# A change to a kernel

A Trainium2 kernel in raw Bass. Each change is traced through the code before it is run; then its result is given, and at the end why.

## The reference

~~~python
import numpy as np
import jax
import jax.numpy as jnp
def _softmax(x, axis=-1):
    return jax.nn.softmax(x, axis=axis)
def _gelu(x):
    return jax.nn.gelu(x, approximate=True)
def _silu(x):
    return jax.nn.silu(x)
def _sigmoid(x):
    return jax.nn.sigmoid(x)
def _layernorm(x, axis=-1, eps=1e-05):
    m = jnp.mean(x, axis=axis, keepdims=True)
    v = jnp.var(x, axis=axis, keepdims=True)
    return (x - m) / jnp.sqrt(v + eps)
def _scatter_add(tgt, idx, src, axis=0):
    return tgt.at[idx].add(src)
def _segment_sum(src, seg, n):
    return jax.ops.segment_sum(src, seg, n)
kernel_name = 'mk_gnn_preln_d1_gnn_r32_fc3a4d'
def setup_inputs(seed: int=0):
    np.random.seed(seed)
    _w = jnp.asarray
    def _rec_inputs():
        import jax
        import jax.numpy as jnp
        _gk = jax.random.key(seed)
        x = -0.0003713 + 1 * jax.random.normal(jax.random.fold_in(_gk, 1), (50000, 256), jnp.float32)
        src = jax.random.randint(jax.random.fold_in(_gk, 2), (25000,), 0, 50000, jnp.int32)
        dst = jax.random.randint(jax.random.fold_in(_gk, 3), (25000,), 0, 50000, jnp.int32)
        _o = jnp.argsort(dst, stable=True)
        src = src[_o]
        dst = dst[_o]
        edge_attr_64 = 0.000189758 + 1.00013 * jax.random.normal(jax.random.fold_in(_gk, 11), (25000, 64), jnp.float32)
        return (x, src, dst, edge_attr_64)
    x, src, dst, edge_attr_64 = _rec_inputs()
    def _L0_gnn_setup():
        import jax, jax.numpy as jnp
        import numpy as np
        N_NODES = 50000
        N_EDGES = 25000
        NODE_DIM = 256
        EDGE_DIM = 64
        HIDDEN = 512
        OUT_DIM = 256
        key = jax.random.key(seed)
        ks = jax.random.split(key, 6)
        node_features = jax.random.normal(ks[0], (N_NODES, NODE_DIM), dtype=jnp.float32)
        edge_index = jax.random.randint(ks[1], (2, N_EDGES), 0, N_NODES, dtype=jnp.int64)
        edge_features = jax.random.normal(ks[2], (N_EDGES, EDGE_DIM), dtype=jnp.float32)
        in_dim = EDGE_DIM + NODE_DIM
        W1 = jax.random.normal(ks[3], (in_dim, HIDDEN), dtype=jnp.float32) * (1.0 / np.sqrt(in_dim))
        b1 = jnp.zeros((HIDDEN,), dtype=jnp.float32)
        W2 = jax.random.normal(ks[4], (HIDDEN, OUT_DIM), dtype=jnp.float32) * (1.0 / np.sqrt(HIDDEN))
        b2 = jnp.zeros((OUT_DIM,), dtype=jnp.float32)
        return {'node_features': node_features, 'edge_index': edge_index, 'edge_features': edge_features, 'W1': W1, 'b1': b1, 'W2': W2, 'b2': b2}
    _L0_gnn_all = _L0_gnn_setup()
    _L0_gnn_in = {k: v for k, v in _L0_gnn_all.items() if k in ('W1', 'b1', 'W2', 'b2')}
    del _L0_gnn_all
    return {'x': x, 'src': src, 'dst': dst, 'edge_attr_64': edge_attr_64, 'L0_gnn_W1': _L0_gnn_in['W1'], 'L0_gnn_b1': _L0_gnn_in['b1'], 'L0_gnn_W2': _L0_gnn_in['W2'], 'L0_gnn_b2': _L0_gnn_in['b2']}
def reference(x, src, dst, edge_attr_64, L0_gnn_W1, L0_gnn_b1, L0_gnn_W2, L0_gnn_b2):
    import jax
    import jax.numpy as jnp
    def _L0_gnn_ref(node_features, edge_index, edge_features, W1, b1, W2, b2):
        import jax, jax.numpy as jnp
        import numpy as np
        N_NODES = 50000
        N_EDGES = 25000
        NODE_DIM = 256
        EDGE_DIM = 64
        HIDDEN = 512
        OUT_DIM = 256
        tgt = edge_index[1]
        agg = jax.ops.segment_sum(edge_features, tgt, num_segments=N_NODES)
        counts = jax.ops.segment_sum(jnp.ones((edge_features.shape[0],), edge_features.dtype), tgt, num_segments=N_NODES)
        agg = agg / jnp.maximum(counts, 1.0)[:, None]
        combined = jnp.concatenate([agg, node_features], axis=1)
        h = jax.nn.relu(combined @ W1 + b1)
        out = h @ W2 + b2
        return out
    edge_index = jnp.stack([src, dst])
    h = jnp.maximum(_layernorm(x, axis=-1), 0.0)
    x = x + _L0_gnn_ref(h, edge_index, edge_attr_64, L0_gnn_W1, L0_gnn_b1, L0_gnn_W2, L0_gnn_b2)
    return x
_drawn_inputs = setup_inputs
def setup_inputs(seed=0):
    import zlib
    import numpy as np
    out = dict(_drawn_inputs(seed))
    spreads = {'L0_gnn_b1': (0.0, 0.1), 'L0_gnn_b2': (0.0, 0.1)}
    factors = {}
    for name, (base, spread) in spreads.items():
        noise = np.random.default_rng([zlib.crc32(name.encode()), seed]).standard_normal(out[name].shape)
        drawn = base * np.exp(spread * noise) if base else spread * noise
        out[name] = jnp.asarray(drawn.astype(out[name].dtype))
    for name, factor in factors.items():
        out[name] = (out[name] * factor).astype(out[name].dtype)
    return out
~~~

## The kernel

This version passes the check below. Parts that the changes do not touch are left out, as marked.

~~~python
from contextlib import ExitStack
import concourse.bass as bass
from concourse import mybir
ALU = mybir.AluOpType
ACT = mybir.ActivationFunctionType
AX_X = mybir.AxisListType.X
F32 = mybir.dt.float32
F32R = mybir.dt.float32r
BF16 = mybir.dt.bfloat16
I32 = mybir.dt.int32
U32 = mybir.dt.uint32
P = 128
SUB = 4
TILE = SUB * P
EPS = 1e-5
def past(eng, sem, value):
    if not isinstance(value, int) or value > 0:
        eng.wait_ge(sem, value)
def build(nc, x, src, dst, edge_attr, w1, b1, w2, b2, out):
    N, D = x.shape
    E, DE = edge_attr.shape
    H = w1.shape[1]
    CD, CH = D // P, H // P
    assert w1.shape[0] == DE + D and w2.shape == (H, D) and 2 * DE == P and CD == 2 and CH == 4
    TILES = -(-N // TILE)
    LAST = N - TILE
    NEW = (TILES - 1) * TILE - LAST
    assert TILES % 2 == 0 and N % TILE
    EP, GR = 125, 10
    ER_ = E // EP
    GP = ER_ // GR
    assert EP * GP * GR == E
    KS = SUB + 1
    CAP = E - P
    SLOTS = E // EP
    NQ = 16
    BLOCKS = N // (EP * NQ)
    assert BLOCKS * EP * NQ == N
    with ExitStack() as ctx:
        def sb(name, shape, dt=F32):
            return ctx.enter_context(nc.sbuf_tensor(name, shape, dt))
        def ps(name, shape, dt=F32):
            return ctx.enter_context(nc.psum_tensor(name, shape, dt))
        def sem(name):
            return ctx.enter_context(nc.semaphore(name))
        ident = sb("ident", [P, P])
# ... lines 47 to 55 left out
        w1_raw = sb("w1_raw", [P, CD, H])
# ... lines 57 to 59 left out
        w1_hi = sb("w1_hi", [P, CD, H], F32R)
        w1_lo = sb("w1_lo", [P, CD, H], F32R)
        wa_hi = sb("wa_hi", [P, H], F32R)
        wb_lo = sb("wb_lo", [P, H], F32R)
# ... lines 64 to 80 left out
        X = [sb(f"X{b}", [P, SUB, D]) for b in range(2)]
        XB = [sb(f"XB{b}", [P, SUB, D]) for b in range(2)]
        O = [sb(f"O{b}", [P, SUB, D]) for b in range(2)]
        HN = [sb(f"HN{b}", [P, SUB, D]) for b in range(2)]
        stats = [sb(f"stats{b}", [P, SUB, 6]) for b in range(2)]
        mv = [sb(f"mv{b}", [P, SUB, 2]) for b in range(2)]
        veps = [sb(f"veps{b}", [P, SUB]) for b in range(2)]
        negm = [sb(f"negm{b}", [P, SUB]) for b in range(2)]
        rstd = [sb(f"rstd{b}", [P, SUB]) for b in range(2)]
        shift = [sb(f"shift{b}", [P, SUB]) for b in range(2)]
        ER = [sb(f"ER{b}", [P, SUB, DE]) for b in range(2)]
        DW = [sb(f"DW{b}", [P, SUB], I32) for b in range(2)]
        rel = [sb(f"rel{b}", [P, SUB]) for b in range(2)]
        ES = [sb(f"ES{b}", [P, SUB, 3 * DE + 2], BF16) for b in range(2)]
        EL = [sb(f"EL{b}", [P, SUB, DE]) for b in range(2)]
        OH = [sb(f"OH{b}", [P, SUB, P], BF16) for b in range(2)]
        cnt = sb("cnt", [P, SUB])
        rcp = sb("rcp", [P, SUB])
        SS = sb("SS", [P, SUB, 3 * DE + 1])
        ml = sb("ml", [P, SUB, DE])
        sums = sb("sums", [P, SUB, DE])
        AG = sb("AG", [P, SUB, DE])
        HT_hi = sb("HT_hi", [P, CD, TILE], F32R)
        HT_lo = sb("HT_lo", [P, CD, TILE], F32R)
        QA = sb("QA", [P, TILE], F32R)
        QB = sb("QB", [P, TILE], F32R)
        H1_hi = sb("H1_hi", [P, CH, TILE], F32R)
        H1_lo = sb("H1_lo", [P, CH, TILE], F32R)
        g_dst = sb("g_dst", [EP, 1], I32)
        g_dstf = sb("g_dstf", [EP, 1])
# ... lines 111 to 124 left out
        g_sums_dram = nc.dram_tensor("g_sums_dram", (N + EP, DE + 1), F32).ap()
        g_means_dram = nc.dram_tensor("g_means_dram", (N, DE), F32).ap()
        g_ids_dram = nc.dram_tensor("g_ids_dram", (N, 1), I32).ap()
        PH = [ps(f"PH{c}", [P, TILE]) for c in range(CD)]
        PA = ps("PA", [P, TILE])
        PS = ps("PS", [P, 2, 256])
        P1 = [ps(f"P1{i}", [P, TILE]) for i in range(2)]
        P2 = [ps(f"P2{i}", [P, 2 * D]) for i in range(2)]
        def bank(t, m):
            return (P1 + P2)[m] if isinstance(t, int) and t == 0 else P1[m % 2]
        def out_bank(j):
            return (P2 + P1)[j]
        def pairs(a):
            return PA[a * DE:(a + 1) * DE, 0:2 * P].rearrange("f (q n) -> f q n", q=2)
        def halves(to, p, a):
            return to[p:p + DE, :].rearrange("f (q a n) -> f q a n", q=2, a=2)[:, :, a, :]
        s_const = sem("s_const")
        s_w = [sem(f"s_w{i}") for i in range(4)]
        s_b2 = sem("s_b2")
        s_zero = sem("s_zero")
# ... lines 145 to 161 left out
        s_ln = sem("s_ln")
# ... lines 163 to 171 left out
        s_rcp = sem("s_rcp")
        s_hl = sem("s_hl")
        s_agg = sem("s_agg")
        s_th = sem("s_th")
        s_ta = sem("s_ta")
        s_hhi = sem("s_hhi")
        s_hlo = sem("s_hlo")
        s_qhi = sem("s_qhi")
        s_qlo = sem("s_qlo")
        s_l1 = sem("s_l1")
        s_1hi = sem("s_1hi")
        s_1lo = sem("s_1lo")
        s_l2 = sem("s_l2")
        s_half = sem("s_half")
        s_fin = sem("s_fin")
        s_out = [sem(f"s_out{b}") for b in range(2)]
        s_gz = sem("s_gz")
# ... lines 189 to 199 left out
        s_gid = sem("s_gid")
        s_gst = sem("s_gst")
        block = ctx.enter_context(nc.Block())
        @block.sync
        def _(sp):
            def load_x(t, b):
                past(sp, s_ln, SUB * (t - 1))
                past(sp, s_xb, t - 1)
                past(sp, s_elo, t - 1)
                past(sp, s_rel, t - 1)
                first = LAST if isinstance(t, int) and t == TILES - 1 else t * TILE
                rows = x[first:first + TILE, :] if isinstance(t, int) else x[bass.ds(first, TILE), :]
                sp.dma_start(X[b][:], rows.rearrange("(j p) d -> p j d", p=P)).then_inc(s_x[b], 16)
            flag = []
            def load_windows(t, b):
                where = [start_i[0:1, t + k * TILES:t + k * TILES + 1] if isinstance(t, int)
                         else start_i[0:1, bass.ds(t + k * TILES, 1)] for k in range(SUB)]
                with sp.If(flag[0] == 0):
                    for k in range(SUB):
                        s = sp.value_load(where[k], min_val=0, max_val=CAP)
                        sp.dma_start(ER[b][:, k, :], edge_attr[bass.ds(s, P), :]).then_inc(s_win[b], 16)
                        sp.dma_start(DW[b][:, k:k + 1],
                                     dst[bass.ds(s, P)].rearrange("(p o) -> p o", o=1)).then_inc(s_win[b], 16)
                with sp.Else():
                    for k in range(SUB):
                        s = sp.value_load(where[k], min_val=0, max_val=N - P)
                        sp.dma_start(ER[b][:, k, :], g_means_dram[bass.ds(s, P), :]).then_inc(s_win[b], 16)
                        sp.dma_start(DW[b][:, k:k + 1], g_ids_dram[bass.ds(s, P), :]).then_inc(s_win[b], 16)
            def store(t, b):
                sp.wait_ge(s_fin, SUB * t + SUB)
                if isinstance(t, int) and t == TILES - 1:
                    j, p = NEW // P, NEW % P
                    rows = out[N - TILE + NEW:N - TILE + (j + 1) * P, :]
                    sp.dma_start(rows, O[b][p:P, j, :]).then_inc(s_out[b], 16)
                    sp.dma_start(out[N - TILE + (j + 1) * P:N, :].rearrange("(j p) d -> p j d", p=P),
                                 O[b][:, j + 1:SUB, :]).then_inc(s_out[b], 16)
                else:
                    rows = out[t * TILE:(t + 1) * TILE, :] if isinstance(t, int) else out[bass.ds(t * TILE, TILE), :]
                    sp.dma_start(rows.rearrange("(j p) d -> p j d", p=P), O[b][:]).then_inc(s_out[b], 16)
            sp.dma_start(dst_a[:], dst.rearrange("(p r) -> p r", p=EP)).then_inc(s_dst, 16)
# ... lines 240 to 251 left out
                sp.wait_ge(s_gst, 1)
            load_windows(0, 0)
            load_windows(1, 1)
            load_x(2, 0)
            load_windows(2, 0)
            for t in range(2):
                load_x(t + 3, (t + 3) % 2)
                load_windows(t + 3, (t + 3) % 2)
                store(t, t % 2)
            with sp.Fori(1, TILES // 2 - 2) as i:
                for h in range(2):
                    load_x(2 * i + (h + 3), (h + 3) % 2)
                    load_windows(2 * i + (h + 3), (h + 3) % 2)
                    store(2 * i + h, h)
            for t in range(TILES - 4, TILES):
                if t + 3 < TILES:
                    load_x(t + 3, (t + 3) % 2)
                    load_windows(t + 3, (t + 3) % 2)
                store(t, t % 2)
            sp.wait_ge(s_out[0], 16 * (TILES // 2))
            sp.wait_ge(s_out[1], 16 * (TILES // 2 + 1))
        @block.gpsimd
        def _(pool):
            pool.memset(dst_b[:], 1 << 20).then_inc(s_zero, 1)
            pool.memset(b1_raw[:], 0.0).then_inc(s_zero, 1)
            pool.iota(thresholds[:], pattern=[[P, KS], [TILE, TILES]], base=0, channel_multiplier=0,
                      allow_small_or_imprecise_dtypes=True).then_inc(s_zero, 1)
            pool.wait_ge(s_zero, 3)
            pool.iota(thresholds[:, :, TILES - 1:TILES], pattern=[[P, KS], [0, 1]], base=LAST, channel_multiplier=0,
                      allow_small_or_imprecise_dtypes=True).then_inc(s_const, 1)
            pool.memset(ones_bf[:], 1.0).then_inc(s_const, 1)
            pool.memset(ones_f[:], 1.0).then_inc(s_const, 1)
            pool.iota(iota_row[:], pattern=[[1, P]], base=0, channel_multiplier=0,
                      allow_small_or_imprecise_dtypes=True).then_inc(s_const, 1)
            pool.iota(iota_bf[:], pattern=[[1, P]], base=0, channel_multiplier=0,
                      allow_small_or_imprecise_dtypes=True).then_inc(s_const, 1)
            pool.iota(part_id[:], pattern=[[0, 1]], base=0, channel_multiplier=1,
                      allow_small_or_imprecise_dtypes=True).then_inc(s_const, 1)
            pool.memset(half[:], -0.5).then_inc(s_const, 1)
            pool.memset(eps[:], EPS).then_inc(s_const, 1)
            pool.iota(base[:], pattern=[[TILE, TILES], [P, SUB]], base=0, channel_multiplier=0,
                      allow_small_or_imprecise_dtypes=True).then_inc(s_const, 1)
            pool.wait_ge(s_const, 9)
            pool.iota(base[:, TILES - 1, :], pattern=[[P, SUB]], base=LAST, channel_multiplier=0,
                      allow_small_or_imprecise_dtypes=True).then_inc(s_const, 1)
            for b in range(2):
                pool.memset(ES[b][:, :, 3 * DE:], 1.0).then_inc(s_const, 1)
            pool.wait_ge(s_const, 12)
            pool.memset(QB[DE:P, :].bitcast(F32), 1.0).then_inc(s_const, 1)
            pool.wait_ge(s_const, 13)
            pool.memset(ident[:], 0.0).then_inc(s_const, 1)
            pool.wait_ge(s_const, 14)
            pool.affine_select(out=ident[:], in_=ident[:], compare_op=ALU.not_equal, fill=1.0, base=0,
                               pattern=[[-1, P]], channel_multiplier=1).then_inc(s_const, 1)
            def norm(t, b):
                pool.wait_ge(s_mv, SUB * t + SUB)
                past(pool, s_ln, SUB * (t - 1))
                pool.tensor_tensor(veps[b][:], mv[b][:, :, 1], eps[:], ALU.add).then_inc(s_pool, 1)
                pool.tensor_scalar(negm[b][:], mv[b][:, :, 0], -1.0, None, ALU.mult).then_inc(s_pool, 1)
                pool.wait_ge(s_pool, 3 * t + 2)
                pool.tensor_tensor(rstd[b][:], veps[b][:], half[:], ALU.pow).then_inc(s_pool, 1)
                pool.wait_ge(s_pool, 3 * t + 3)
                pool.tensor_tensor(shift[b][:], negm[b][:], rstd[b][:], ALU.mult).then_inc(s_norm, 1)
            def edges_left(t, b):
                pool.wait_ge(s_ehi, t + 1)
                pool.tensor_tensor(EL[b][:], ER[b][:], ES[b][:, :, 0:DE], ALU.subtract).then_inc(s_el, 1)
            def edges_low(t, b):
                pool.wait_ge(s_emid, t + 1)
                pool.tensor_tensor(ES[b][:, :, 2 * DE:3 * DE], EL[b][:], ES[b][:, :, DE:2 * DE],
                                   ALU.subtract).then_inc(s_elo, 1)
            def residual_in(t, b):
                past(pool, s_fin, SUB * (t - 1))
                pool.wait_ge(s_x[b], 16 * (t // 2 + 1) if isinstance(t, int) else 8 * t + (16 - 8 * b))
                pool.tensor_tensor(XB[b][:], X[b][:], b2_row[:].unsqueeze(1).to_broadcast([P, SUB, D]),
                                   ALU.add).then_inc(s_xb, 1)
            def means(t):
                pool.wait_ge(s_sc, 2 * t + 2)
                pool.tensor_tensor(ml[:], SS[:, :, DE:2 * DE], SS[:, :, 2 * DE:3 * DE], ALU.add).then_inc(s_hl, 1)
                pool.wait_ge(s_hl, 2 * t + 1)
                pool.tensor_tensor(sums[:], SS[:, :, 0:DE], ml[:], ALU.add).then_inc(s_hl, 1)
                pool.wait_ge(s_hl, 2 * t + 2)
                pool.wait_ge(s_rcp, t + 1)
                past(pool, s_ta, t)
                pool.tensor_tensor(AG[:], sums[:], rcp[:].unsqueeze(2).to_broadcast([P, SUB, DE]),
                                   ALU.mult).then_inc(s_agg, 1)
            pool.wait_ge(s_whi, 1)
            pool.tensor_tensor(w1_lo[:], w1_raw[:], w1_hi[:], ALU.subtract).then_inc(s_wlo, 1)
            pool.wait_ge(s_whi, 5)
            pool.tensor_tensor(w2_both[:, :, 1, :], w2_raw[:], w2_both[:, :, 0, :], ALU.subtract).then_inc(s_wlo, 1)
            for t in range(2):
                norm(t, t)
# ... lines 343 to 406 left out
        @block.scalar
        def _(act):
            act.dma_start(b2_row[:], b2.rearrange("(o d) -> o d", o=1).to_broadcast([P, D])).then_inc(s_b2, 16)
            act.dma_start(w1_raw[:], w1[DE:DE + D, :].rearrange("(c p) h -> p c h", p=P)).then_inc(s_w[0], 16)
            for a in range(2):
                act.dma_start(wa_raw[a * DE:(a + 1) * DE, :], w1[0:DE, :]).then_inc(s_w[1], 16)
            act.wait_ge(s_zero, 3)
            for p in (64, 96):
                act.dma_start(b1_raw[p:p + 1, :], b1.rearrange("(o h) -> o h", o=1)).then_inc(s_w[2], 16)
            for a in range(2):
                act.dma_start(w2_raw[:, 2 * a:2 * a + 2, :],
                              w2[2 * a * P:2 * (a + 1) * P, :].rearrange("(c p) d -> p c d", p=P)).then_inc(s_w[3], 16)
            def layernorm(t, b):
                past(act, s_th, 2 * (t - 1))
                act.wait_ge(s_norm, t + 1)
                for j in range(SUB):
                    act.activation(HN[b][:, j, :], X[b][:, j, :], ACT.Relu, bias=shift[b][:, j:j + 1],
                                   scale=rstd[b][:, j:j + 1]).then_inc(s_ln, 1)
            def edges_high(t, b):
                act.wait_ge(s_win[b], 128 * (t // 2 + 1) if isinstance(t, int) else 64 * t + (128 - 64 * b))
                past(act, s_sum, 2 * (t - 1))
                act.activation(ES[b][:, :, 0:DE], ER[b][:], ACT.Copy).then_inc(s_ehi, 1)
            def edges_middle(t, b):
                act.wait_ge(s_el, t + 1)
                act.activation(ES[b][:, :, DE:2 * DE], EL[b][:], ACT.Copy).then_inc(s_emid, 1)
            def transposed_high(t):
                past(act, s_l1, CH * t)
                for c in range(CD):
                    act.wait_ge(s_th, 2 * t + c + 1)
                    act.activation(HT_hi[:, c, :], PH[c][:], ACT.Copy).then_inc(s_hhi, 1)
            def means_high(t):
                past(act, s_l1, CH * t)
                act.wait_ge(s_ta, t + 1)
                for a in range(2):
                    act.activation(halves(QB, 0, a), pairs(a), ACT.Copy).then_inc(s_qhi, 1)
                act.wait_ge(s_qhi, 3 * t + 2)
                act.activation(QA[0:DE, :], QB[0:DE, :], ACT.Copy).then_inc(s_qhi, 1)
            def sums_out(t, q):
                act.wait_ge(s_sum, 2 * t + q + 1)
                past(act, s_agg, t)
                act.activation(SS[:, 2 * q:2 * q + 2, :], PS[:, :, 0:3 * DE + 1], ACT.Copy).then_inc(s_sc, 1)
            def hidden_high(t, later=True):
                for m in range(CH):
                    act.wait_ge(s_l1, CH * t + m + 1)
                    if m == 0:
                        past(act, s_l2, SUB * t)
                    act.activation(H1_hi[:, m, :], bank(t, m)[:], ACT.Relu).then_inc(s_1hi, 1)
                    if m < 2 and later:
                        sums_out(t + 1, m)
            act.wait_ge(s_w[0], 16)
            act.activation(w1_hi[:], w1_raw[:], ACT.Copy).then_inc(s_whi, 1)
            act.wait_ge(s_w[1], 32)
            act.activation(wa_hi[:], wa_raw[:], ACT.Copy).then_inc(s_whi, 1)
            act.wait_ge(s_w[2], 32)
            act.activation(b1_hi[DE:P, :], b1_raw[DE:P, :], ACT.Copy).then_inc(s_whi, 1)
            act.activation(wb_lo[64:96, :], b1_raw[64:96, :], ACT.Copy).then_inc(s_whi, 1)
            act.wait_ge(s_w[3], 32)
            act.activation(w2_both[:, :, 0, :], w2_raw[:], ACT.Copy).then_inc(s_whi, 1)
            layernorm(0, 0)
            transposed_high(0)
            layernorm(1, 1)
            edges_high(0, 0)
            edges_middle(0, 0)
            sums_out(0, 0)
# ... lines 471 to 494 left out
        def _(dve):
            def stat(t, b, js):
                if js[0] == 0:
                    dve.wait_ge(s_x[b], 16 * (t // 2 + 1) if isinstance(t, int) else 8 * t + (16 - 8 * b))
                    past(dve, s_mv, SUB * (t - 1))
                for j in js:
                    dve.bn_stats(stats[b][:, j, :], X[b][:, j, :]).then_inc(s_stats, 1)
            def ends(t, b):
                dve.wait_ge(s_win[b], 128 * (t // 2 + 1) if isinstance(t, int) else 64 * t + (128 - 64 * b))
                first = base[:, t, :] if isinstance(t, int) else base[:, bass.ds(t, 1), :].rearrange("p o j -> p (o j)")
                dve.tensor_tensor(rel[b][:], DW[b][:], first, ALU.subtract).then_inc(s_rel, 1)
            def aggregate(t, b):
                past(dve, s_norm, t - 1)
                dve.wait_ge(s_stats, SUB * t + SUB)
                if not isinstance(t, int):
                    ends(t, b)
                for j in range(SUB):
                    dve.bn_aggr(mv[b][:, j, :], stats[b][:, j, :]).then_inc(s_mv, 1)
# ... lines 513 to 532 left out
            dve.tensor_copy(start_i[:], start_f[:]).then_inc(s_srch, 1)
            dve.tensor_tensor(reach[:], end_f[:], start_f[:, 0:SUB * TILES], ALU.subtract).then_inc(s_srch, 1)
            dve.wait_ge(s_srch, 6)
            dve.tensor_reduce(longest[:], reach[:], AX_X, ALU.max).then_inc(s_srch, 1)
# ... lines 537 to 541 left out
            dve.tensor_copy(flag_i[:], flag_f[:]).then_inc(s_start, 1)
            def counts(t):
                dve.wait_ge(s_sc, 2 * t + 2)
                past(dve, s_agg, t)
                dve.tensor_scalar(cnt[:], SS[:, :, 3 * DE], 1.0, None, ALU.max).then_inc(s_cnt, 1)
                dve.wait_ge(s_cnt, t + 1)
                dve.reciprocal(rcp[:], cnt[:]).then_inc(s_rcp, 1)
            def transposed_low(t):
                for c in range(CD):
                    dve.wait_ge(s_hhi, 2 * t + c + 1)
                    dve.tensor_tensor(HT_lo[:, c, :], PH[c][:], HT_hi[:, c, :], ALU.subtract).then_inc(s_hlo, 1)
            def means_low(t):
                dve.wait_ge(s_qhi, 3 * t + 2)
                for a in range(2):
                    dve.tensor_tensor(halves(QA, DE, a), pairs(a), halves(QB, 0, a), ALU.subtract).then_inc(s_qlo, 1)
            def hidden_low(t, m):
                dve.wait_ge(s_1hi, CH * t + m + 1)
                dve.scalar_tensor_tensor(out=H1_lo[:, m, :], in0=bank(t, m)[:], scalar=0.0, in1=H1_hi[:, m, :],
                                         op0=ALU.max, op1=ALU.subtract).then_inc(s_1lo, 1)
            def residual(t, b, j):
                dve.wait_ge(s_l2, SUB * t + j + 1)
                if j == 0:
                    dve.wait_ge(s_xb, t + 1)
                    past(dve, s_out[b], 16 * (t // 2) if isinstance(t, int) else 8 * t - 8 * b)
                dve.tensor_tensor(XB[b][:, j, :], out_bank(j)[:, D:2 * D], XB[b][:, j, :], ALU.add).then_inc(s_half, 1)
                dve.wait_ge(s_half, SUB * t + j + 1)
                dve.tensor_tensor(O[b][:, j, :], out_bank(j)[:, 0:D], XB[b][:, j, :], ALU.add).then_inc(s_fin, 1)
            def step(t, b, later=True, latest=True):
                hidden_low(t, 0)
                if latest:
                    stat(t + 2, b, (0, 1))
                hidden_low(t, 1)
                if latest:
                    stat(t + 2, b, (2, 3))
                if later:
                    counts(t + 1)
                hidden_low(t, 2)
                if latest:
                    aggregate(t + 2, b)
                    if isinstance(t, int):
                        ends(t + 2, b)
                    onehot(t + 2, b)
                hidden_low(t, 3)
                if later:
                    transposed_low(t + 1)
                residual(t, b, 0)
                if later:
                    means_low(t + 1)
                for j in range(1, SUB):
                    residual(t, b, j)
            transposed_low(0)
            dve.wait_ge(s_whi, 3)
            dve.tensor_tensor(wb_lo[0:DE, :], wa_raw[0:DE, :], wa_hi[0:DE, :], ALU.subtract).then_inc(s_wblo, 1)
            dve.tensor_tensor(wb_lo[96:P, :], b1_raw[96:P, :], b1_hi[96:P, :], ALU.subtract).then_inc(s_wblo, 1)
            stat(1, 1, range(SUB))
            aggregate(1, 1)
            dve.wait_ge(s_start, 1)
            flag = dve.value_load(flag_i[0:1, 0:1], min_val=0, max_val=1 << 20)
            with dve.If(flag != 0):
                dve.wait_ge(s_const, 10)
                dve.tensor_copy(start_i[:], thresholds[0:1].rearrange("p k t -> p (k t)")).then_inc(s_gst, 1)
                with dve.Fori(0, SLOTS) as i:
# ... lines 604 to 614 left out
                    dve.scalar_tensor_tensor(out=g_move[:], in0=part_id[0:EP, :], scalar=float(N), in1=g_dstf[:],
                                             op0=ALU.add, op1=ALU.subtract).then_inc(s_gv, 1)
                    dve.wait_ge(s_gv, 9 * i + 7)
                    dve.scalar_tensor_tensor(out=g_idx[:], in0=g_move[:], scalar=g_count[:], in1=g_dstf[:],
# ... lines 619 to 630 left out
            def onehot(t, b):
                dve.wait_ge(s_rel, t + 1)
                past(dve, s_sum, 2 * (t - 1))
                for j in range(SUB):
                    dve.tensor_scalar(OH[b][:, j, :], iota_bf[:], rel[b][:, j:j + 1], None,
                                      ALU.is_equal).then_inc(s_oh, 1)
# ... lines 637 to 651 left out
        def _(pe):
# ... lines 653 to 657 left out
            pe.wait_ge(s_fall, 1)
            pe.matmul(PA[0:1, 0:1], ones_f[0:EP, :], fall[:], start=True, stop=True).then_inc(s_found, 1)
            pe.wait_ge(s_const, 15)
            def edge_sums(t, b, q):
                if q == 0:
                    pe.wait_ge(s_oh, SUB * t + SUB)
                    pe.wait_ge(s_elo, t + 1)
                past(pe, s_sc, 2 * t + q)
                for j in range(2):
                    k = 2 * q + j
                    last = pe.matmul(PS[:, j, 0:3 * DE + 1], OH[b][:, k, :], ES[b][:, k, 0:3 * DE + 1], start=True,
                                     stop=True)
                last.then_inc(s_sum, 1)
            def transposes(t, b):
                pe.wait_ge(s_ln, SUB * t + SUB)
                past(pe, s_hlo, 2 * t)
                for c in range(CD):
                    for j in range(SUB):
                        if c == CD - 1 and j == SUB - 1 and not (isinstance(t, int) and t == 0):
                            pe.wait_ge(s_agg, t + 1)
                            past(pe, s_qhi, 3 * t)
                            past(pe, s_qlo, 2 * t)
                        last = pe.transpose(PH[c][:, j * P:(j + 1) * P], HN[b][:, j, c * P:(c + 1) * P], ident[:])
                    last.then_inc(s_th, 1)
            def mean_transposes():
                for q in range(SUB // 2):
                    last = pe.transpose(PA[:, q * P:(q + 1) * P], AG[:, 2 * q:2 * q + 2, :].rearrange("p j d -> p (j d)"),
                                        ident[:])
                last.then_inc(s_ta, 1)
            def layer1_nodes(t, m):
                if m == 0:
                    pe.wait_ge(s_hlo, 2 * t + 2)
                if not (isinstance(t, int) and t == 0):
                    if m < 2:
                        pe.wait_ge(s_fin, SUB * t + m - 1)
                    else:
                        pe.wait_ge(s_1lo, CH * t + m - 1)
                cols = slice(m * P, (m + 1) * P)
                for c in range(CD):
                    pe.matmul(bank(t, m)[:], w1_hi[:, c, cols], HT_hi[:, c, :], start=(c == 0), stop=False)
                    pe.matmul(bank(t, m)[:], w1_hi[:, c, cols], HT_lo[:, c, :], start=False, stop=False)
                    pe.matmul(bank(t, m)[:], w1_lo[:, c, cols], HT_hi[:, c, :], start=False, stop=False)
            def layer1_means(t, m):
                if m == 0:
                    pe.wait_ge(s_qlo, 2 * t + 2)
                    pe.wait_ge(s_qhi, 3 * t + 3)
                cols = slice(m * P, (m + 1) * P)
                pe.matmul(bank(t, m)[:], wa_hi[:, cols], QA[:], start=False, stop=False)
                pe.matmul(bank(t, m)[:], wb_lo[:, cols], QB[:], start=False, stop=True).then_inc(s_l1, 1)
            def layer2(t):
                if isinstance(t, int) and t == 0:
                    pe.wait_ge(s_1lo, CH)
                for j in range(SUB):
                    rows = slice(j * P, (j + 1) * P)
                    for m in range(CH):
                        if j == 0:
                            pe.wait_ge(s_1lo, CH * t + m + 1)
                        pe.matmul(out_bank(j)[:], H1_hi[:, m, rows], w2_both[:, m, :, :].rearrange("p a d -> p (a d)"),
                                  start=(m == 0), stop=False)
                        last = pe.matmul(out_bank(j)[:, 0:D], H1_lo[:, m, rows], w2_both[:, m, 0, :],
                                         start=False, stop=(m == CH - 1))
                    last.then_inc(s_l2, 1)
            def step(t, b, later=True):
                for m in range(CH):
                    if not (isinstance(t, int) and t == 0):
                        layer1_nodes(t, m)
                    layer1_means(t, m)
                    if m < 2 and later:
                        edge_sums(t + 1, 1 - b, m)
                if later:
                    transposes(t + 1, 1 - b)
                    mean_transposes()
                layer2(t)
            transposes(0, 0)
            pe.wait_ge(s_wlo, 1)
            layer1_nodes(0, 0)
            layer1_nodes(0, 1)
            pe.wait_ge(s_start, 1)
            flag = pe.value_load(flag_i[0:1, 0:1], min_val=0, max_val=1 << 20)
            with pe.If(flag != 0):
                with pe.Fori(0, SLOTS) as i:
                    pe.wait_ge(s_gv, 9 * i + 2)
                    pe.transpose(PA[0:EP, 0:EP], g_row[:], ident[0:EP, 0:EP]).then_inc(s_gp, 1)
                    pe.wait_ge(s_gv, 9 * i + 3)
                    pe.matmul(PS[0:EP, 0, 0:DE + 1], g_same[:], g_edges[:], start=True, stop=True).then_inc(s_gp, 1)
            edge_sums(0, 0, 0)
            edge_sums(0, 0, 1)
            layer1_nodes(0, 2)
            layer1_nodes(0, 3)
            pe.wait_ge(s_agg, 1)
            mean_transposes()
            pe.wait_ge(s_wlo, 2)
            pe.wait_ge(s_wblo, 2)
            pe.wait_ge(s_whi, 5)
# ... lines 752 to 756 left out
            step(TILES - 2, 0)
            step(TILES - 1, 1, later=False)
_INS = ["x", "src", "dst", "edge_attr_64", "L0_gnn_W1", "L0_gnn_b1", "L0_gnn_W2", "L0_gnn_b2"]
def kernel(**inputs):
# ... lines 761 to 766 left out
    for name in _INS:
        a = _np.ascontiguousarray(inputs[name])
        arrays[f"in_{name}_dram"] = a
        args.append(nc.dram_tensor(f"in_{name}_dram", a.shape, _mybir.dt.from_np(a.dtype), kind="ExternalInput").ap())
    shape = arrays["in_x_dram"].shape
    args.append(nc.dram_tensor("out_0_dram", shape, _mybir.dt.float32, kind="ExternalOutput").ap())
# ... lines 773 to 776 left out
~~~

## The check

Each version is built for the chip and then run in the instruction-level simulator with its race detector on. The run must end, and the outputs must be finite and agree with the reference within bounds. A version can fail by a data race, a semaphore race, a deadlock, NaN or inf, wrong values, a read of memory that it has not written, or a refusal by the build. The simulator fills memory that was never written with NaN and refuses most reads of bytes that still belong to an earlier tile. The race detector takes semaphore waits and drains, with what follows from them, as order. Queue order serves between TensorE's matmuls and transposes, except in the row-tile case below; on another engine it does not order a compute instruction's write after an earlier compute instruction's read, whatever the distance. It also counts as data races, when nothing orders them, two engines on one PSUM bank and 32-partition quadrant, reads included; two matmuls from different row tiles of one tiling mode into one bank and quadrant; and two Pool instructions in which different Q7 cores both read or both write the same 16 partitions, the cores being counted from each operand's start partition. A wait on an engine's compute instruction covers its earlier compute instructions. Most reads of SBUF or PSUM bytes last written under another tensor's name are refused, padding included.

## Change 1, to the kernel above

~~~diff
--- before.py
+++ after.py
@@ -22,6 +22,11 @@
     H = w1.shape[1]
     CD, CH = D // P, H // P
     assert w1.shape[0] == DE + D and w2.shape == (H, D) and 2 * DE == P and CD == 2 and CH == 4
+    QP = 32
+    QN = P // QP
+    QF = D // QN
+    MOVED = 16 * QN
+    assert QF == CD * QP
     TILES = -(-N // TILE)
     LAST = N - TILE
     NEW = (TILES - 1) * TILE - LAST
@@ -82,6 +87,7 @@
         XB = [sb(f"XB{b}", [P, SUB, D]) for b in range(2)]
         O = [sb(f"O{b}", [P, SUB, D]) for b in range(2)]
         HN = [sb(f"HN{b}", [P, SUB, D]) for b in range(2)]
+        HQ = [sb(f"HQ{b}", [P, SUB * QN, QF]) for b in range(2)]
         stats = [sb(f"stats{b}", [P, SUB, 6]) for b in range(2)]
         mv = [sb(f"mv{b}", [P, SUB, 2]) for b in range(2)]
         veps = [sb(f"veps{b}", [P, SUB]) for b in range(2)]
@@ -100,6 +106,7 @@
         ml = sb("ml", [P, SUB, DE])
         sums = sb("sums", [P, SUB, DE])
         AG = sb("AG", [P, SUB, DE])
+        HT = sb("HT", [P, CD, TILE])
         HT_hi = sb("HT_hi", [P, CD, TILE], F32R)
         HT_lo = sb("HT_lo", [P, CD, TILE], F32R)
         QA = sb("QA", [P, TILE], F32R)
@@ -125,13 +132,12 @@
         g_sums_dram = nc.dram_tensor("g_sums_dram", (N + EP, DE + 1), F32).ap()
         g_means_dram = nc.dram_tensor("g_means_dram", (N, DE), F32).ap()
         g_ids_dram = nc.dram_tensor("g_ids_dram", (N, 1), I32).ap()
-        PH = [ps(f"PH{c}", [P, TILE]) for c in range(CD)]
         PA = ps("PA", [P, TILE])
         PS = ps("PS", [P, 2, 256])
-        P1 = [ps(f"P1{i}", [P, TILE]) for i in range(2)]
+        P1 = [ps(f"P1{i}", [P, TILE]) for i in range(4)]
         P2 = [ps(f"P2{i}", [P, 2 * D]) for i in range(2)]
-        def bank(t, m):
-            return (P1 + P2)[m] if isinstance(t, int) and t == 0 else P1[m % 2]
+        def bank(m):
+            return P1[(m + 2) % CH]
         def out_bank(j):
             return (P2 + P1)[j]
         def pairs(a):
@@ -172,6 +178,7 @@
         s_rcp = sem("s_rcp")
         s_hl = sem("s_hl")
         s_agg = sem("s_agg")
+        s_hq = [sem(f"s_hq{b}") for b in range(2)]
         s_th = sem("s_th")
         s_ta = sem("s_ta")
         s_hhi = sem("s_hhi")
@@ -200,6 +207,10 @@
         s_gid = sem("s_gid")
         s_gst = sem("s_gst")
         block = ctx.enter_context(nc.Block())
+        def into_quadrants(eng, b):
+            for q in range(QN):
+                eng.dma_start(HQ[b][q * QP:(q + 1) * QP, :, :],
+                              HN[b][:, :, q * QF:(q + 1) * QF]).then_inc(s_hq[b], 16)
         @block.sync
         def _(sp):
             def load_x(t, b):
@@ -225,6 +236,9 @@
                         s = sp.value_load(where[k], min_val=0, max_val=N - P)
                         sp.dma_start(ER[b][:, k, :], g_means_dram[bass.ds(s, P), :]).then_inc(s_win[b], 16)
                         sp.dma_start(DW[b][:, k:k + 1], g_ids_dram[bass.ds(s, P), :]).then_inc(s_win[b], 16)
+            def move(t, b):
+                sp.wait_ge(s_ln, SUB * t + SUB)
+                into_quadrants(sp, b)
             def store(t, b):
                 sp.wait_ge(s_fin, SUB * t + SUB)
                 if isinstance(t, int) and t == TILES - 1:
@@ -252,21 +266,26 @@
                 sp.wait_ge(s_gst, 1)
             load_windows(0, 0)
             load_windows(1, 1)
+            move(1, 1)
             load_x(2, 0)
             load_windows(2, 0)
             for t in range(2):
                 load_x(t + 3, (t + 3) % 2)
                 load_windows(t + 3, (t + 3) % 2)
+                move(t + 2, t % 2)
                 store(t, t % 2)
             with sp.Fori(1, TILES // 2 - 2) as i:
                 for h in range(2):
                     load_x(2 * i + (h + 3), (h + 3) % 2)
                     load_windows(2 * i + (h + 3), (h + 3) % 2)
+                    move(2 * i + (h + 2), h)
                     store(2 * i + h, h)
             for t in range(TILES - 4, TILES):
                 if t + 3 < TILES:
                     load_x(t + 3, (t + 3) % 2)
                     load_windows(t + 3, (t + 3) % 2)
+                if t + 2 < TILES:
+                    move(t + 2, t % 2)
                 store(t, t % 2)
             sp.wait_ge(s_out[0], 16 * (TILES // 2))
             sp.wait_ge(s_out[1], 16 * (TILES // 2 + 1))
@@ -407,7 +426,9 @@
         @block.scalar
         def _(act):
             act.dma_start(b2_row[:], b2.rearrange("(o d) -> o d", o=1).to_broadcast([P, D])).then_inc(s_b2, 16)
-            act.dma_start(w1_raw[:], w1[DE:DE + D, :].rearrange("(c p) h -> p c h", p=P)).then_inc(s_w[0], 16)
+            for q in range(QN):
+                act.dma_start(w1_raw[q * QP:(q + 1) * QP, :, :],
+                              w1[DE + q * QF:DE + (q + 1) * QF, :].rearrange("(c f) h -> f c h", f=QP)).then_inc(s_w[0], 16)
             for a in range(2):
                 act.dma_start(wa_raw[a * DE:(a + 1) * DE, :], w1[0:DE, :]).then_inc(s_w[1], 16)
             act.wait_ge(s_zero, 3)
@@ -417,7 +438,7 @@
                 act.dma_start(w2_raw[:, 2 * a:2 * a + 2, :],
                               w2[2 * a * P:2 * (a + 1) * P, :].rearrange("(c p) d -> p c d", p=P)).then_inc(s_w[3], 16)
             def layernorm(t, b):
-                past(act, s_th, 2 * (t - 1))
+                past(act, s_hq[b], MOVED * (t // 2) if isinstance(t, int) else MOVED // 2 * t - MOVED // 2 * b)
                 act.wait_ge(s_norm, t + 1)
                 for j in range(SUB):
                     act.activation(HN[b][:, j, :], X[b][:, j, :], ACT.Relu, bias=shift[b][:, j:j + 1],
@@ -431,9 +452,9 @@
                 act.activation(ES[b][:, :, DE:2 * DE], EL[b][:], ACT.Copy).then_inc(s_emid, 1)
             def transposed_high(t):
                 past(act, s_l1, CH * t)
+                act.wait_ge(s_th, t + 1)
                 for c in range(CD):
-                    act.wait_ge(s_th, 2 * t + c + 1)
-                    act.activation(HT_hi[:, c, :], PH[c][:], ACT.Copy).then_inc(s_hhi, 1)
+                    act.activation(HT_hi[:, c, :], HT[:, c, :], ACT.Copy).then_inc(s_hhi, 1)
             def means_high(t):
                 past(act, s_l1, CH * t)
                 act.wait_ge(s_ta, t + 1)
@@ -450,10 +471,10 @@
                     act.wait_ge(s_l1, CH * t + m + 1)
                     if m == 0:
                         past(act, s_l2, SUB * t)
-                    act.activation(H1_hi[:, m, :], bank(t, m)[:], ACT.Relu).then_inc(s_1hi, 1)
+                    act.activation(H1_hi[:, m, :], bank(m)[:], ACT.Relu).then_inc(s_1hi, 1)
                     if m < 2 and later:
                         sums_out(t + 1, m)
-            act.wait_ge(s_w[0], 16)
+            act.wait_ge(s_w[0], 16 * QN)
             act.activation(w1_hi[:], w1_raw[:], ACT.Copy).then_inc(s_whi, 1)
             act.wait_ge(s_w[1], 32)
             act.activation(wa_hi[:], wa_raw[:], ACT.Copy).then_inc(s_whi, 1)
@@ -463,8 +484,10 @@
             act.wait_ge(s_w[3], 32)
             act.activation(w2_both[:, :, 0, :], w2_raw[:], ACT.Copy).then_inc(s_whi, 1)
             layernorm(0, 0)
+            act.wait_ge(s_ln, SUB)
+            into_quadrants(act, 0)
+            layernorm(1, 1)
             transposed_high(0)
-            layernorm(1, 1)
             edges_high(0, 0)
             edges_middle(0, 0)
             sums_out(0, 0)
@@ -546,17 +569,25 @@
                 dve.tensor_scalar(cnt[:], SS[:, :, 3 * DE], 1.0, None, ALU.max).then_inc(s_cnt, 1)
                 dve.wait_ge(s_cnt, t + 1)
                 dve.reciprocal(rcp[:], cnt[:]).then_inc(s_rcp, 1)
+            def transpose(t, b):
+                past(dve, s_hlo, 2 * t)
+                dve.wait_ge(s_hq[b], MOVED * (t // 2 + 1) if isinstance(t, int)
+                            else MOVED // 2 * t + (MOVED - MOVED // 2 * b))
+                dve.transpose(HT[:].rearrange("p c (k n) -> p k c n", n=QP),
+                              HQ[b][:].rearrange("p k (c f) -> p k c f", f=QP)).then_inc(s_th, 1)
             def transposed_low(t):
                 for c in range(CD):
                     dve.wait_ge(s_hhi, 2 * t + c + 1)
-                    dve.tensor_tensor(HT_lo[:, c, :], PH[c][:], HT_hi[:, c, :], ALU.subtract).then_inc(s_hlo, 1)
+                    if c == 0:
+                        past(dve, s_l1, CH * t)
+                    dve.tensor_tensor(HT_lo[:, c, :], HT[:, c, :], HT_hi[:, c, :], ALU.subtract).then_inc(s_hlo, 1)
             def means_low(t):
                 dve.wait_ge(s_qhi, 3 * t + 2)
                 for a in range(2):
                     dve.tensor_tensor(halves(QA, DE, a), pairs(a), halves(QB, 0, a), ALU.subtract).then_inc(s_qlo, 1)
             def hidden_low(t, m):
                 dve.wait_ge(s_1hi, CH * t + m + 1)
-                dve.scalar_tensor_tensor(out=H1_lo[:, m, :], in0=bank(t, m)[:], scalar=0.0, in1=H1_hi[:, m, :],
+                dve.scalar_tensor_tensor(out=H1_lo[:, m, :], in0=bank(m)[:], scalar=0.0, in1=H1_hi[:, m, :],
                                          op0=ALU.max, op1=ALU.subtract).then_inc(s_1lo, 1)
             def residual(t, b, j):
                 dve.wait_ge(s_l2, SUB * t + j + 1)
@@ -573,15 +604,16 @@
                 hidden_low(t, 1)
                 if latest:
                     stat(t + 2, b, (2, 3))
-                if later:
-                    counts(t + 1)
-                hidden_low(t, 2)
-                if latest:
                     aggregate(t + 2, b)
                     if isinstance(t, int):
                         ends(t + 2, b)
+                hidden_low(t, 2)
+                if later:
+                    counts(t + 1)
+                    transpose(t + 1, 1 - b)
+                hidden_low(t, 3)
+                if latest:
                     onehot(t + 2, b)
-                hidden_low(t, 3)
                 if later:
                     transposed_low(t + 1)
                 residual(t, b, 0)
@@ -589,12 +621,13 @@
                     means_low(t + 1)
                 for j in range(1, SUB):
                     residual(t, b, j)
+            stat(1, 1, range(SUB))
+            aggregate(1, 1)
+            transpose(0, 0)
             transposed_low(0)
             dve.wait_ge(s_whi, 3)
             dve.tensor_tensor(wb_lo[0:DE, :], wa_raw[0:DE, :], wa_hi[0:DE, :], ALU.subtract).then_inc(s_wblo, 1)
             dve.tensor_tensor(wb_lo[96:P, :], b1_raw[96:P, :], b1_hi[96:P, :], ALU.subtract).then_inc(s_wblo, 1)
-            stat(1, 1, range(SUB))
-            aggregate(1, 1)
             dve.wait_ge(s_start, 1)
             flag = dve.value_load(flag_i[0:1, 0:1], min_val=0, max_val=1 << 20)
             with dve.If(flag != 0):
@@ -668,18 +701,10 @@
                     last = pe.matmul(PS[:, j, 0:3 * DE + 1], OH[b][:, k, :], ES[b][:, k, 0:3 * DE + 1], start=True,
                                      stop=True)
                 last.then_inc(s_sum, 1)
-            def transposes(t, b):
-                pe.wait_ge(s_ln, SUB * t + SUB)
-                past(pe, s_hlo, 2 * t)
-                for c in range(CD):
-                    for j in range(SUB):
-                        if c == CD - 1 and j == SUB - 1 and not (isinstance(t, int) and t == 0):
-                            pe.wait_ge(s_agg, t + 1)
-                            past(pe, s_qhi, 3 * t)
-                            past(pe, s_qlo, 2 * t)
-                        last = pe.transpose(PH[c][:, j * P:(j + 1) * P], HN[b][:, j, c * P:(c + 1) * P], ident[:])
-                    last.then_inc(s_th, 1)
-            def mean_transposes():
+            def mean_transposes(t):
+                pe.wait_ge(s_agg, t + 1)
+                past(pe, s_qhi, 3 * t)
+                past(pe, s_qlo, 2 * t)
                 for q in range(SUB // 2):
                     last = pe.transpose(PA[:, q * P:(q + 1) * P], AG[:, 2 * q:2 * q + 2, :].rearrange("p j d -> p (j d)"),
                                         ident[:])
@@ -687,26 +712,21 @@
             def layer1_nodes(t, m):
                 if m == 0:
                     pe.wait_ge(s_hlo, 2 * t + 2)
-                if not (isinstance(t, int) and t == 0):
-                    if m < 2:
-                        pe.wait_ge(s_fin, SUB * t + m - 1)
-                    else:
-                        pe.wait_ge(s_1lo, CH * t + m - 1)
+                if m >= 2:
+                    past(pe, s_fin, SUB * (t - 1) + m + 1)
                 cols = slice(m * P, (m + 1) * P)
                 for c in range(CD):
-                    pe.matmul(bank(t, m)[:], w1_hi[:, c, cols], HT_hi[:, c, :], start=(c == 0), stop=False)
-                    pe.matmul(bank(t, m)[:], w1_hi[:, c, cols], HT_lo[:, c, :], start=False, stop=False)
-                    pe.matmul(bank(t, m)[:], w1_lo[:, c, cols], HT_hi[:, c, :], start=False, stop=False)
+                    pe.matmul(bank(m)[:], w1_hi[:, c, cols], HT_hi[:, c, :], start=(c == 0), stop=False)
+                    pe.matmul(bank(m)[:], w1_hi[:, c, cols], HT_lo[:, c, :], start=False, stop=False)
+                    pe.matmul(bank(m)[:], w1_lo[:, c, cols], HT_hi[:, c, :], start=False, stop=False)
             def layer1_means(t, m):
                 if m == 0:
                     pe.wait_ge(s_qlo, 2 * t + 2)
                     pe.wait_ge(s_qhi, 3 * t + 3)
                 cols = slice(m * P, (m + 1) * P)
-                pe.matmul(bank(t, m)[:], wa_hi[:, cols], QA[:], start=False, stop=False)
-                pe.matmul(bank(t, m)[:], wb_lo[:, cols], QB[:], start=False, stop=True).then_inc(s_l1, 1)
+                pe.matmul(bank(m)[:], wa_hi[:, cols], QA[:], start=False, stop=False)
+                pe.matmul(bank(m)[:], wb_lo[:, cols], QB[:], start=False, stop=True).then_inc(s_l1, 1)
             def layer2(t):
-                if isinstance(t, int) and t == 0:
-                    pe.wait_ge(s_1lo, CH)
                 for j in range(SUB):
                     rows = slice(j * P, (j + 1) * P)
                     for m in range(CH):
@@ -725,10 +745,8 @@
                     if m < 2 and later:
                         edge_sums(t + 1, 1 - b, m)
                 if later:
-                    transposes(t + 1, 1 - b)
-                    mean_transposes()
+                    mean_transposes(t + 1)
                 layer2(t)
-            transposes(0, 0)
             pe.wait_ge(s_wlo, 1)
             layer1_nodes(0, 0)
             layer1_nodes(0, 1)
@@ -744,8 +762,7 @@
             edge_sums(0, 0, 1)
             layer1_nodes(0, 2)
             layer1_nodes(0, 3)
-            pe.wait_ge(s_agg, 1)
-            mean_transposes()
+            mean_transposes(0)
             pe.wait_ge(s_wlo, 2)
             pe.wait_ge(s_wblo, 2)
             pe.wait_ge(s_whi, 5)
~~~

### Trace

**Step 1. Hunks in order.**
- Constants: QP=32, QN=4, QF=64, MOVED=64.
- New SBUF: `HQ[b]` [128,16,64] and `HT` [128,2,512].
- PSUM: `PH` goes, `P1` grows to 4, `bank(m)` is `P1[(m+2)%4]`.
- New semaphores `s_hq[b]`; `s_th` now counts one per tile.
- `into_quadrants`: four SBUF-to-SBUF DMAs from `HN[b]` to `HQ[b]`, issued by `move` on SP and once by ACT.
- `w1_raw` load is split in four with permuted rows; its wait becomes 64.
- `layernorm` waits on `s_hq[b]`; `transposed_high/low` read `HT`.
- DVE: new `transpose`, reordered `step` and prologue.
- PE: `transposes` removed, `mean_transposes(t)` carries its waits; `layer1_nodes` and `layer2` waits change.

**Step 2. PSUM space.** PA, PS, four P1 and two P2 make 8 banks of 2 KiB. That fits exactly. SBUF grows by 2·4096 + 4096 = 12 KiB per partition; the total cannot be formed because declarations are left out, but the printed large ones are far below the limit.

**Step 3. Bank reuse.** `bank` gives P1[2], P1[3], P1[0], P1[1] for m=0..3, and `out_bank` gives P2[0], P2[1], P1[0], P1[1]. Does layer 1 of tile t overwrite layer 2 output still being read? For m=2, `past(pe, s_fin, SUB * (t - 1) + m + 1)` is 4(t-1)+3, which is residual j=2 of tile t-1, the reader of P1[0]. For m=3 it is 4(t-1)+4, the reader of P1[1]. For m=0,1 the readers were `hidden_high` and `hidden_low` of t-1, and `layer2(t-1)` had already waited for `s_1lo` up to 4(t-1)+4. Layer 2 into P2 follows the wait for s_fin=4t made at m=3. At t=0, P1[0] is rewritten at j=2 after all four `s_1lo` waits. No bank conflict here.

**Step 4. HN and HQ reuse.** Can `layernorm(2)` overwrite HN[0] while the DMA reads it? Its wait is MOVED·(2//2)=64, all four DMAs of tile 0. With i = t//2, the other form, for t=2i+h with b=h, gives 32(2i+h)-32h = 64i, correct. Can `move(2)` overwrite HQ[0] before `transpose(0)` has read it? `move` waits for s_ln=12; that follows s_norm=3, which follows s_mv=12 from `aggregate(2)` in DVE step 0, later on the DVE than `transpose(0)`. Ordered. `transpose(t)` waits 64(t//2+1), or 32t+64-32b = 64(i+1). The Trainium skill says that only the full 16 per DMA means the data has landed, and the full sum of four is awaited, with no fifth in flight.

**Step 5. HT reuse.** `transpose(t+1)` waits `s_hlo` ≥ 2(t+1), and each `transposed_low` waited for the `s_hhi` of the ACT read. Both readers are covered. HT_lo is guarded by `past(dve, s_l1, CH * t)`.

**Step 6. Deadlock at the start.** DVE runs `stat(1)`, `aggregate(1)`, then `transpose(0,0)`, which needs ACT's DMAs after `layernorm(0,0)`. ACT then runs `layernorm(1,1)`, needing s_mv=8, already issued by DVE. `transposed_high(0)` needs s_th=1. SP's `move(1,1)` needs s_ln=8. Nothing in this ring waits backward. In step t, `transpose(t+1)` needs `move(t+1)`, which stands before `store(t-1)` on SP and after `store(t-2)`; its s_ln comes from `layernorm(t+1)`, whose place in the ACT loop is left out. `counts(t+1)` needs `sums_out(t+1,1)`, issued after m=1. No cycle shows on the printed lines.

**Step 7. Weight permutation.** For each q, `w1[DE + q*QF ...].rearrange("(c f) h -> f c h", f=QP)` puts feature q·64+c·32+f at partition q·32+f, slot c. What does HT hold? The DVE transpose turns each 32×32 block in place within its partition quadrant: HT[q·32+f, c, k·32+r] = HQ[q·32+r, k, c·32+f]. HQ quadrant q holds features q·64 onward, so the feature is q·64+c·32+f. The contraction axis matches.

**Step 8. Node order.** Which node sits in column k·32+r? The DMA destination `HQ[b][q * QP:(q + 1) * QP, :, :]` is [32,16,64]; the source `HN[b][:, :, q * QF:(q + 1) * QF]` is [128,4,64]. Both hold 32768 elements, but the shapes differ. Paired in element order, source run p·4+j equals destination run r·16+k, so p = 4r + k//4 and j = k%4.

By hand: p=0, j=0 goes to r=0, k=0, column 0. p=0, j=1 goes to r=0, k=1, column 32. p=1, j=0 goes to run 4: r=0, k=4, column 128. p=4, j=0 goes to run 16: r=1, k=0, column 1.

What order do the consumers use? `load_x` loads "(j p) d -> p j d". `halves` with `(q a n)` puts the mean of AG[n, 2q+a] at column (2q+a)·128+n, so QA and QB use column j·128+p. `layer2` takes `rows = slice(j * P, (j + 1) * P)`, and `residual` adds the result to `XB[b][:, j, :]`, partition p. The wanted column is therefore j·128+p: node (p=0, j=1) belongs in column 128, but that column holds (p=1, j=0). Node (1,0) belongs in column 1, but that column holds (4,0).

**Step 9. Is the permutation undone somewhere?** Candidates are the HT view in `transpose` ("p c (k n) -> p k c n", a plain k·32+n), the reads `HT[:, c, :]`, the H1 columns, `store`, and `load_x`. None reorders columns, and the diff alters no other access. Layer 1 thus adds the means of one node to the normalised features of another, and the result lands on the wrong node's residual. The values are finite and of ordinary size, since each column is still some real node; the errors are of order one in almost every row.

**Step 10. Legality.** The transpose operands are [128,16,2,32] fp32 in SBUF, partition plus three free dims, with both block sides 32. The Trainium skill allows 32×32 blocks SBUF to SBUF. Both DMA sides take partitions from dim 0. Whether the builder accepts a DMA with unequal shapes of equal size is not something the Trainium skill states; a refusal there would come first.

**Step 11. Weighing.** Orders, banks and counts close. The node permutation of step 8 is certain on every schedule if the DMA builds, and it touches every tile. The alternative is a refusal of the mismatched DMA shapes. The forecast is finite wrong values.

Verdict before the run: it gives wrong values (chance of passing: 7 in 100).

### Result

The version gave wrong values.

~~~text
output 0 (50000, 256): relative error 4.022e-01 (under 2e-2 is asked for); farthest at (3457, 204): -0.6723092198371887 for 1.7333354949951172
~~~

## Trying a fix

Step 8 found this fault. Row 3457 of output 0 is tile 6, `j=3`, `p=1`, so column 385; that column holds run `r=1`, `k=12`, which is `p=7`, `j=0`, row 3079. Step 9's mismatch explains relative error 4.022e-01. Equal-shaped copies must place `k = 4*j + p//32`.

~~~diff
--- before.py
+++ after.py
@@ -26,5 +26,5 @@
     QN = P // QP
     QF = D // QN
-    MOVED = 16 * QN
+    MOVED = 16 * QN * QN
     assert QF == CD * QP
     TILES = -(-N // TILE)
@@ -210,6 +210,8 @@
         def into_quadrants(eng, b):
             for q in range(QN):
-                eng.dma_start(HQ[b][q * QP:(q + 1) * QP, :, :],
-                              HN[b][:, :, q * QF:(q + 1) * QF]).then_inc(s_hq[b], 16)
+                to = HQ[b][q * QP:(q + 1) * QP, :, :].rearrange("r (j a) f -> r j a f", a=QN)
+                for a in range(QN):
+                    eng.dma_start(to[:, :, a, :],
+                                  HN[b][a * QP:(a + 1) * QP, :, q * QF:(q + 1) * QF]).then_inc(s_hq[b], 16)
         @block.sync
         def _(sp):
~~~

Each copy is now [32, 4, 64] on both sides, and partition `a*32+r`, slot `j` reaches block `4*j+a`, hence column `j*128+p`. Sixteen copies per tile raise `MOVED` to 256; both kinds of `s_hq` wait follow it, and the last count is 12544. No memory is added. The main risks are the larger semaphore count and a second value error hidden by the first, neither of which the printed lines suggest. Chance of passing: 86 in 100.

The patched version passed the check.

The run confirms that equal-shaped copies and `MOVED = 16 * QN * QN` pass the check; the patched version was not run on a chip. The patch cures the fault: the data itself now lands in the consumers' column order, and no wait is loosened. It keeps the block transpose, `HT` and the permuted `w1_raw` load. It gives up the four large copies per tile for sixteen smaller ones. No printed line shows another place to mend.

## Why change 1 failed

The rule is index arithmetic in the code: column 128j+p of `HT` must hold the same node as that column of `QA` and `QB`, and `layer2` and `residual` take it by that number. Before the change, `pe.transpose` wrote `HN[b][:, j, ...]` to `PH[c][:, j * P:(j + 1) * P]`, which gave that order directly.

Under the pairing of step 8, only columns 0 and 511 of a tile were right. A chip following the same addresses would give the same wrong values (not run).

The trace in hindsight. Step 8 decided it, with the true cause, and its samples recount correctly. Step 9 closed the escape by finding no reordering in the consumers.

The result settles step 10's doubt: the check builds and runs the DMA with unequal shapes. The pairing in element order fits the wrong values, but the patched version does not test it, since its copies have equal shapes. Step 6 rested partly on the left-out ACT loop, and step 2's SBUF total on left-out declarations; this version ran to the end, so neither a deadlock nor a space refusal came.

To carry over. When DMA copies and a block transpose replace a full transpose, follow a few elements, not the first and the last alone, through both index maps to the final column. Check the free (row) order against every consumer as well as the contraction order against the weights.
